# A change to a kernel

A Trainium2 kernel in raw Bass. Each change is traced through the code before it is run; then its result is given, and at the end why.

## The inputs

From the reference program:

~~~python
kernel_name = 'mk_adaln_d1_jaxref_r8_db7c1e'
~~~

The reference program's inputs, by name, type and shape:

~~~text
L0_attn_x: float32 [16, 256, 128]
L0_attn_Wqkv: float32 [128, 384]
L0_attn_bqkv: float32 [384]
L0_attn_Wln: float32 [128, 128]
L0_attn_bln: float32 [128]
L0_ffn_Wqkv: float32 [6, 128, 3072]
L0_ffn_q_scale: float32 [6, 64]
L0_ffn_k_scale: float32 [6, 64]
L0_ffn_Wo: float32 [6, 1024, 128]
L0_ffn_ln_g: float32 [6, 128]
L0_ffn_ln_b: float32 [6, 128]
L0_ffn_W1: float32 [6, 128, 682]
L0_ffn_b1: float32 [6, 682]
L0_ffn_W2: float32 [6, 341, 128]
L0_ffn_b2: float32 [6, 128]
L0_c: float32 [16, 128]
L0_wmod: float32 [128, 768]
~~~

## The kernel

This version passes the check below. Parts that the changes do not touch are left out, as marked.

~~~python
from contextlib import ExitStack
import numpy as np
import concourse.bass as bass
from concourse import mybir
F32 = mybir.dt.float32
BF16 = mybir.dt.bfloat16
ALU = mybir.AluOpType
ACT = mybir.ActivationFunctionType
AX_X = mybir.AxisListType.X
P = 128
BATCH, TOKENS, DIM = 16, 256, 128
DEPTH, HEADS, DIM_HEAD, WINDOW = 6, 16, 64, 32
INNER = HEADS * DIM_HEAD
DIM_INNER = int(DIM * 4 * 2 / 3)
QK_SCALE = 8.0
PAIRS = HEADS // 2
TILES = TOKENS // P
WINDOWS = TOKENS // WINDOW
WPT = P // WINDOW
KEYS = 2 * WINDOW
PADDED = TOKENS + WINDOW
FCHUNKS = -(-DIM_INNER // P)
FSIZE = [min(P, DIM_INNER - P * c) for c in range(FCHUNKS)]
# ... lines 24 to 27 left out
PARTS = 4
# ... lines 29 to 34 left out
CREDIT = 1
A_KIND = [("qk", n) for n in range(13)] + [("turn", 0), ("qk", 13), ("kn", 0), ("qk", 14), ("kn", 1), ("qk", 15),
# ... lines 37 to 48 stand in the diff
        kind = next(k for k in kinds if word.startswith(k))
        rest = word[len(kind):]
# ... lines 51 to 61 stand in the diff
        def sb(name, shape, dt=F32):
            return ctx.enter_context(nc.sbuf_tensor(name, shape, dt))
        def sem(name):
            return ctx.enter_context(nc.semaphore(name))
        score_ps = [ctx.enter_context(nc.psum_tensor(f"score_ps{e}", [P, 512], F32)) for e in range(2)]
        ring_ps = [ctx.enter_context(nc.psum_tensor(f"ring_ps{i}", [P, 512], F32)) for i in range(2)]
        out_ps = [ctx.enter_context(nc.psum_tensor(f"out_ps{e}", [P, 512], F32)) for e in range(2)]
        turn_ps = ctx.enter_context(nc.psum_tensor("turn_ps", [P, 512], F32))
        small_ps = ctx.enter_context(nc.psum_tensor("small_ps", [P, 512], F32))
        norm2_ps = small_ps[:, 0:4 * HEADS].rearrange("p (t n) -> p t n", t=TILES)
        ident = sb("ident", [P, P])
# ... lines 73 to 78 left out
        center = sb("center", [P, P])
        ones_col = sb("ones_col", [P, 1])
# ... lines 81 to 87 stand in the diff
        w2 = sb("w2", [P, FCHUNKS, DIM])
        qk_scales = sb("qk_scales", [P, 4])
# ... lines 90 to 95 left out
        xs = sb("xs", [P, PADDED])
# ... lines 97 to 102 left out
        rk_rest = sb("rk_rest", [P, TILES, HEADS])
        rk_bf = sb("rk_bf", [P, TILES, 3, HEADS], BF16)
# ... lines 105 to 111 stand in the diff
        probs = [sb(f"probs{i}", [P, PAIRS, 2, KEYS]) for i in range(TILES)]
# ... lines 113 to 120 stand in the diff
        xc_sq = sb("xc_sq", [P, TOKENS])
        log_var = sb("log_var", [P, TOKENS])
# ... lines 123 to 125 left out
        gate = sb("gate", [P, FCHUNKS, TOKENS])
        hidden = sb("hidden", [P, FCHUNKS, TOKENS])
# ... lines 128 to 144 stand in the diff
            if len(shape) == 3:
                return view.rearrange("p (a b c) -> p a b c", b=shape[1], c=shape[2])
            return view
# ... lines 148 to 174 left out
        pair_rstd, pair_xn = (qt[1][:, 2 * i:2 * i + 2, :].rearrange("p a c -> p (a c)") for i in range(2))
        x_fin = [qt[h][:, 0:2, :] for h in range(2)]
# ... lines 177 to 182 stand in the diff
        x_landed = sem("x_landed")
        wqkv_landed = sem("wqkv_landed")
        wv_landed = sem("wv_landed")
        scales_landed = sem("scales_landed")
        late_landed = sem("late_landed")
        consts_ready = sem("consts_ready")
        memset_done = sem("memset_done")
        gates_passed = sem("gates_passed")
        wrot_ready, tables_ready = sem("wrot_ready"), sem("tables_ready")
        c_exp, c_dve, c_turned, c_copied, c_mod = (sem(n) for n in ("c_exp", "c_dve", "c_turned", "c_copied", "c_mod"))
        (l_turned, l_x0, l_kept, l_mod, l_mu, l_xc, l_sq, l_var, l_log, l_rstd, l_xn, l_h) = (
            sem("l_" + n) for n in "turned x0 kept mod mu xc sq var log rstd xn h".split())
        (p_qkv, p_mean, p_sq, p_inv, p_n, p_nsq, p_kcol, p_n2, p_norm, p_r, p_qfin, p_qturned, p_qcopied, p_vtok,
         p_kvps, p_kv, p_t2, p_vt2, p_wln, p_branch, p_x1, p_kept) = (
            sem("p_" + n) for n in
            ("qkv mean sq inv n nsq kcol n2 norm r qfin qturned qcopied vtok kvps kv t2 vt2 wln branch x1 "
# ... lines 199 to 212 stand in the diff
                             "log_ready", "rstd_ready", "xg_ready", "w1_ready", "gelu_ready",
                             "hidden_ready", "w2_ready", "x_ready"))
        e_fin, e_turned, e_out, e_mod, out_landed = ([sem(f"{n}{h}") for h in range(2)] for n in
                                                     ("e_fin", "e_turned", "e_out", "e_mod", "out_landed"))
        def at(g, per_batch, n=0):
            return g * per_batch + (CREDIT + n)
        def start_with_credit(eng, *sems):
            for s in sems:
                eng.sem_inc(s, CREDIT)
        def batch(step, g, b, parity, ahead=True, behind=True, b_ahead=None, b_behind=None, new_layer=None):
# ... lines 223 to 230 stand in the diff
                else:
                    step(s, g, b, parity, None)
        def walk(eng, step):
            def middle(g0):
                with eng.Fori(0, BATCH // 2 - 1) as pair:
                    b = pair * 2 + 1
                    batch(step, g0 + b, b, 1)
# ... lines 238 to 244 stand in the diff
                g0 = layer * BATCH
                middle(g0)
# ... lines 247 to 249 left out
            g0 = (DEPTH - 1) * BATCH
            middle(g0)
# ... lines 252 to 258 stand in the diff
            with eng.Fori(0, BATCH - 2) as x:
                body(x + 1, True, True, True)
# ... lines 261 to 264 left out
        def columns(b):
            return bass.ds(b * TOKENS, TOKENS)
# ... lines 267 to 277 stand in the diff
        block = ctx.enter_context(nc.Block())
        @block.sync
        def _(sp):
# ... lines 281 to 293 left out
            with sp.Fori(0, BATCH) as b:
                sp.wait_ge(l_turned, at(b, 1))
                sp.dma_start(x_in[:, :, :], x_dram[bass.ds(b, 1), :, :, :].rearrange("a p t c -> (a p) t c")
                             ).then_inc(x_landed, 16)
            def row(name, layer):
                return t[name][bass.ds(layer, 1)]
            def column(name, layer, lo, hi):
# ... lines 301 to 307 stand in the diff
                    for n, name in enumerate(("L0_ffn_q_scale", "L0_ffn_k_scale")):
                        base = DIM_HEAD * e
                        sp.dma_start(qk_scales[base:base + DIM_HEAD, 2 * n:2 * n + 1],
                                     column(name, layer, 0, DIM_HEAD)).then_inc(scales_landed, 16)
                        sp.dma_start(qk_scales[base:base + HALF, 2 * n + 1:2 * n + 2],
# ... lines 313 to 320 stand in the diff
                             ).then_inc(late_landed, 16)
                sp.dma_start(w1[:, :], row("L0_ffn_W1", layer).rearrange("a p n -> (a p) n")).then_inc(late_landed, 16)
                for c, size in enumerate(FSIZE):
                    sp.dma_start(w2[0:size, c, :], row("L0_ffn_W2", layer)[:, P * c:P * c + size, :]
                                 .rearrange("a p n -> (a p) n")).then_inc(late_landed, 16)
                    for n in range(2):
                        at_ = DIM_INNER * n + P * c
# ... lines 328 to 332 left out
            with sp.Fori(0, BATCH // 4) as four:
                for h in range(2):
                    sp.wait_ge(e_out[h], at(four, 1, 1))
                    sp.dma_start(out_dram[:, bass.ds(four * 4 + 2 * h, 2), :, :],
                                 x_out[h].rearrange("p b (t c) -> p b t c", t=TILES)).then_inc(out_landed[h], 16)
            for h in range(2):
                sp.wait_ge(out_landed[h], 16 * (BATCH // 4) + CREDIT)
        late_per_layer = 2 + 3 * FCHUNKS + 3
# ... lines 341 to 347 stand in the diff
            pool.memset(ones_col[:, :], 1.0)
            for i in range(2):
# ... lines 350 to 361 left out
            def step(s, g, b, parity, layer):
                if s == ("NR", 0):
                    pool.wait_ge(r_ready, at(g, 2, 1))
                    pool.wait_ge(proj_ready, at(g, A_STEPS))
                    alone(pool)
                    pool.tensor_copy(rk_bf[:, :, 0, :], rk[:, :, :]).then_inc(rk_parts, 1)
                    pool.wait_ge(rk_parts, at(g, 4, 1))
                    pool.tensor_tensor(rk_rest[:, :, :], rk[:, :, :], rk_bf[:, :, 0, :], ALU.subtract
                                       ).then_inc(rk_parts, 1)
                    pool.wait_ge(rk_parts, at(g, 4, 2))
                    alone(pool)
                    pool.tensor_copy(rk_bf[:, :, 1, :], rk_rest[:, :, :]).then_inc(rk_parts, 1)
# ... lines 374 to 379 stand in the diff
                    pool.wait_ge(wqkv_landed, layer * 16 + 16)
                    alone(pool)
                    pool.wait_ge(scales_landed, layer * (16 * scales_per_layer) + 16 * scales_per_layer)
                    alone(pool)
                    for n in range(4):
                        last = pool.tensor_scalar(tables[:, n // 2, n % 2, :], rotary[:, n, :],
                                                  qk_scales[:, n:n + 1], None, ALU.mult)
                    last.then_inc(tables_ready, 1)
                    for a in range(2):
                        last = pool.tensor_copy(w_halves(wrot, 0)[:, :, a, :], w_halves(wqkv, 0)[:, :, 1 - a, :])
                    last.then_inc(wrot_ready, 1)
                kind, n = A_KIND[s[1]]
                if kind == "qk":
                    pool.wait_ge(prod_ready, at(g, QK_STEPS, n + 1))
                    if n == 0:
                        pool.wait_ge(kn_ready, at(g, KN_STEPS))
                    dst = k_raw[:, n, :] if n < PAIRS else qt[parity][:, n - PAIRS, :]
                    pool.tensor_tensor(dst, prod[n % 2][:, 0, :], prod[n % 2][:, 1, :], ALU.add
                                       ).then_inc(rot_ready, 1)
# ... lines 399 to 405 stand in the diff
            nc.scalar.activation(cond_e[:, :], cond[:, :], ACT.Exp, bias=zero_col[0:BATCH, :], scale=-1.0
                                 ).then_inc(c_exp, 1)
# ... lines 408 to 462 left out
            act.wait_ge(x_ready, at(BATCH, 1))
            def step(s, g, b, parity, layer):
                kind = s[0]
                if kind == "A":
                    what, n = A_KIND[s[1]]
                    if what == "qk":
                        act.wait_ge(prod_ready, at(g, QK_STEPS, n + 1))
# ... lines 470 to 479 stand in the diff
                    act.wait_ge(r_ready, at(g, 2, half))
                    nc.scalar.activation(norms_[:, :, HEADS * half:HEADS * (half + 1)],
                                         norm2[:, :, HEADS * half:HEADS * (half + 1)], ACT.Sqrt,
                                         bias=zero_col[:, :], scale=QK_SCALE ** -2 if half else 1.0
                                         ).then_inc(norms_ready, 1)
                    if half:
                        nc.scalar.preload_act_table_set(LN_EXP_SET)
                if kind == "E":
# ... lines 488 to 495 stand in the diff
                            last = nc.scalar.activation(
                                probs[i][:, j, e, :], score_ps[e][:, KEYS * j:KEYS * (j + 1)], ACT.Exp,
                                bias=neg_max[:, h:h + 1], scale=rq[parity][:, i, h:h + 1],
                                accum_out=sums[i][:, h:h + 1])
# ... lines 500 to 505 stand in the diff
                    nc.scalar.activation(xc_sq[:, :], out_ps[1][:, 0:TOKENS], ACT.Square, bias=zero_col[:, :]
                                         ).then_inc(xcsq_ready, 1)
                if kind == "VAR":
                    act.wait_ge(var_ready, at(g, 1, 1))
                    nc.scalar.activation(log_var[:, :], out_ps[0][:, TOKENS:2 * TOKENS], ACT.Ln, bias=ln_eps[:, :]
                                         ).then_inc(log_ready, 1)
                    act.wait_ge(log_ready, at(g, 1, 1))
# ... lines 513 to 515 left out
                if kind == "W1":
                    c = s[1]
                    size = FSIZE[c]
# ... lines 519 to 525 left out
            with act.Fori(0, BATCH // 4) as four:
                for h in range(2):
                    act.wait_ge(e_turned[h], at(four, 1, 1))
                    act.wait_ge(out_landed[h], four * 16 + CREDIT)
                    nc.scalar.activation(x_out[h].rearrange("p b n -> p (b n)"), end_ps[h][:, :], ACT.Copy
# ... lines 531 to 538 stand in the diff
            dve.wait_ge(consts_landed, 16 * n_consts)
            dve.wait_ge(memset_done, 1)
# ... lines 541 to 644 left out
            def step(s, g, b, parity, layer):
                kind = s[0]
                if kind == "XS":
                    if layer is not None:
                        dve.wait_ge(wqkv_landed, layer * 16 + 16)
                        alone(dve)
                        for a in range(2):
                            last = V.tensor_copy(w_halves(wrot, INNER)[:, :, a, :],
                                                 w_halves(wqkv, INNER)[:, :, 1 - a, :])
# ... lines 654 to 660 stand in the diff
                                    ).then_inc(xs_ready, 1)
                if kind == "A":
                    what, n = A_KIND[s[1]]
                    if s[1] == 0 and layer is not None:
                        dve.wait_ge(tables_ready, at(layer, 1, 1))
                    if what == "qk":
                        dve.wait_ge(proj_ready, at(g, A_STEPS, s[1] + 1))
# ... lines 668 to 672 left out
                    if what == "turn":
                        dve.wait_ge(proj_ready, at(g, A_STEPS, s[1] + 1))
                        turn = bank_of(s)[0:3 * HEADS, 0:TOKENS // 2].bitcast(BF16)
                        V.tensor_copy(rkt[:, :], turn).then_inc(rkt_ready, 1)
                    if what == "kn":
                        dve.wait_ge(proj_ready, at(g, A_STEPS, s[1] + 1))
                        dve.wait_ge(rot_ready, at(g, QK_STEPS, PAIRS))
# ... lines 680 to 688 stand in the diff
                    dve.wait_ge(norm2_ready, at(g, QK_STEPS, PAIRS * (half + 1)))
                    dve.wait_ge(norms_ready, at(g, 2, half))
                    V.tensor_scalar(norm2[:, :, heads], norm2_ps[:, :, heads], NORM_EPS2, None, ALU.max
                                    ).then_inc(clamped, 1)
                if kind == "NR" and s[1] == 1:
                    dve.wait_ge(norms_ready, at(g, 2, 2))
                    V.reciprocal(rq[parity][:, :, :], norms_[:, :, HEADS:2 * HEADS]).then_inc(r_ready, 1)
# ... lines 696 to 699 left out
                if kind == "S" and s[2] == 1:
                    i = s[1]
                    dve.wait_ge(s_ready, at(g, TILES, i + 1))
# ... lines 703 to 705 left out
                    last.then_inc(max_ready, 1)
                    dve.wait_ge(max_ready, at(g, TILES, i + 1))
                    dve.wait_ge(r_ready, at(g, 2, 2))
# ... lines 709 to 741 stand in the diff
                        V.tensor_tensor(b1_full[0:size, :, c0:c1], sums_[0:size, :, c0:c1],
                                        b1[0:size, :, c0:c1], ALU.add)
                if kind == "WO":
                    dve.wait_ge(wo_ready, at(g, 1, 1))
                    dve.wait_ge(cen_ready, at(g, 1))
# ... lines 747 to 757 left out
                if kind == "W1":
                    c = s[1]
                    size = FSIZE[c]
# ... lines 761 to 771 left out
            with dve.Fori(0, BATCH // 4) as four:
                for h in range(2):
# ... lines 774 to 780 left out
                    for n in range(2):
                        b = four * 4 + (2 * h + n)
                        last = V.scalar_tensor_tensor(out=x_fin[h][:, n, :], in0=x_all[:, columns(b)],
                                                      scalar=mod_b[:, 2 * h + n:2 * h + n + 1],
                                                      in1=x1_all[:, columns(b)], op0=ALU.mult, op1=ALU.add)
# ... lines 786 to 792 stand in the diff
            pe.wait_ge(consts_landed, 16 * n_consts)
            pe.wait_ge(memset_done, 1)
            pe.wait_ge(consts_ready, 1)
            pe.wait_ge(c_dve, 3)
            pe.transpose(small_ps[:, 0:BATCH], cond[:, :], ident[0:BATCH, 0:BATCH]).then_inc(c_turned, 1)
# ... lines 798 to 802 left out
            def first_body(i, first, attend, second):
# ... lines 804 to 851 left out
                mm(out_ps[0][:, 0:TOKENS], kv[:, :], q_fin_t[:, :], start=False, stop=True).then_inc(p_t2, 1)
                pe.wait_ge(p_vt2, at(i, 1, 1))
                mm(turn_ps[:, 0:TOKENS], w_ln[:, :], vt2[:, :], start=True, stop=True).then_inc(p_wln, 1)
            first_block(pe, first_body)
            def bank_free(g, s):
# ... lines 857 to 863 stand in the diff
                r = RING.index(s)
                if r >= 2:
                    read_out(g, RING[r - 2])
# ... lines 867 to 874 stand in the diff
                    pe.wait_ge(rkt_ready, at(g, 1, 1))
            def norms(g, n):
                pe.wait_ge(sq_ready, at(g, QK_STEPS, n + 1))
                if n % PAIRS == 0:
                    pe.wait_ge(clamped, at(g, 2, n // PAIRS))
# ... lines 880 to 884 left out
            def step(s, g, b, parity, layer):
                kind = s[0]
                if kind == "A":
# ... lines 888 to 905 left out
                    if what == "turn":
# ... lines 907 to 912 left out
                        last.then_inc(proj_ready, 1)
                    if what == "kn":
                        pe.wait_ge(rkt_ready, at(g, 1, 1))
                        for a in range(2):
                            last = mm(ring[:, TOKENS * a:TOKENS * (a + 1)], head_sel_bf[:, 2 * n + a, :], rkt[:, :],
                                      start=True, stop=True)
                        last.then_inc(proj_ready, 1)
# ... lines 920 to 935 stand in the diff
                        pe.wait_ge(exp_ready, at(g, TILES * PARTS, PARTS * i))
# ... lines 937 to 939 left out
                    if i == 0:
                        pe.wait_ge(kn_ready, at(g, KN_STEPS, KN_STEPS // 2 * (half + 1)))
                        pe.wait_ge(rot_ready, at(g, QK_STEPS, PAIRS + PAIRS // 2 * (half + 1)))
                        alone(pe)
                    for j in range(PAIRS // 2 * half, PAIRS // 2 * (half + 1)):
                        for w in range(WPT):
                            for e in range(2):
                                q0 = P * i + WINDOW * w
                                last = mm(score_ps[e][WINDOW * w:WINDOW * (w + 1), KEYS * j:KEYS * (j + 1)],
                                          qt[parity][64 * e:64 * e + 64, j, q0:q0 + WINDOW],
                                          kt[parity][64 * e:64 * e + 64, j, q0:q0 + KEYS],
# ... lines 951 to 1002 stand in the diff
                            last = mm(out_ps[1][0:size, FCHUNKS * n + c:FCHUNKS * n + c + 1], w1[:, col:col + size],
                                      ln_vecs[:, 1:2], start=True, stop=True)
                    last.then_inc(b1_turned, 1)
                if kind == "CEN":
                    pe.wait_ge(xs1_ready, at(g, 1, 1))
                    mm(out_ps[1][:, 0:TOKENS], center[:, :], xs1[:, :], start=True, stop=True).then_inc(cen_ready, 1)
# ... lines 1009 to 1013 left out
                if kind == "W1":
                    c = s[1]
                    size = FSIZE[c]
                    pe.wait_ge(xg_ready, at(g, 1, 1))
                    if c >= 2:
                        pe.wait_ge(hidden_ready, at(g, FCHUNKS, c - 1))
# ... lines 1020 to 1022 left out
                                  start=True, stop=True)
# ... lines 1024 to 1030 stand in the diff
                    last.then_inc(w2_ready, 1)
            walk(pe, step)
# ... lines 1033 to 1042 left out
def shape_constants():
    half = np.arange(0, DIM_HEAD, 2, dtype=np.float32)
# ... lines 1045 to 1090 left out
~~~

## The check

Each version is built for the chip and then run in the instruction-level simulator with its race detector on. The run must end, and the outputs must be finite and agree with the reference within bounds. A version can fail by a data race, a semaphore race, a deadlock, NaN or inf, wrong values, a read of memory that it has not written, or a refusal by the build. The simulator fills memory that was never written with NaN and refuses most reads of bytes that still belong to an earlier tile. The race detector takes semaphore waits and drains, with what follows from them, as order. Queue order serves between TensorE's matmuls and transposes, except in the row-tile case below; on another engine it does not order a compute instruction's write after an earlier compute instruction's read, whatever the distance. It also counts as data races, when nothing orders them, two engines on one PSUM bank and 32-partition quadrant, reads included; two matmuls from different row tiles of one tiling mode into one bank and quadrant; and two Pool instructions in which different Q7 cores both read or both write the same 16 partitions, the cores being counted from each operand's start partition. A wait on an engine's compute instruction covers its earlier compute instructions. Most reads of SBUF or PSUM bytes last written under another tensor's name are refused, padding included.

## Change 1, to the kernel above

~~~diff
--- before.py
+++ after.py
@@ -37,12 +37,12 @@
                                            ("kn", 2), ("kn", 3)]
 A_STEPS = len(A_KIND)
 SCHEDULE = """
-S00 S01 E00 WO V1 E01 V4 CEN E02 V3 VAR V6 V5 E03 V7 W10 XS W11 S10 W12 A0 S11 A1 W2 E10 A2 T00 E11
-A3 T01 A4 PV00 E12 E13 PV01 TS A5 T10 A6 T11 A7 PV10 A8 OT00 A9 NC0 PV11 NS0 A10 NR0 A11 OT01 A12
-A13 OT10 A14 A15 A16 A17 A18 A19 AV0 A20 OT11 NL AV2 NC1 NS1 NR1
+S00 S01 E00 WO XS E01 A0 CEN E02 A1 A2 E03 VAR PN00 PN01 A3 T00 W10 S10 T01 W11 S11 A4 W12 Y00 A5 E10 A6 Y01 W2 E11 A7
+E12 A8 PN10 E13 T10 A9 PN11 TS XW0 A10 T11 NC0 NS0 NR0 A11 Y10 XW1 A12 Y11 A13 A14 A15 A16 A17 A18 A19 A20 NL NC1 NS1
+NR1
 """
 def steps_of(text):
-    kinds = ("PV", "OT", "AV", "NL", "TS", "WO", "CEN", "VAR", "W1", "XS", "W2", "NC", "NS", "NR", "S", "V", "E", "T",
+    kinds = ("PN", "XW", "NL", "TS", "WO", "CEN", "VAR", "W1", "XS", "W2", "NC", "NS", "NR", "S", "Y", "E", "T",
              "A")
     steps = []
     for word in text.split():
@@ -51,11 +51,13 @@
         steps.append((kind, int(rest)) if kind == "A" else (kind, *(int(c) for c in rest)))
     return steps
 SCHEDULE = steps_of(SCHEDULE)
-RING = ([("V", s[1]) if s[0] == "AV" else s for s in SCHEDULE
-         if s[0] == "AV" or s[0] == "A" and A_KIND[s[1]][0] != "kn"] + [s for s in SCHEDULE if s[0] == "V"])
-V_ORDER = [s[1] for s in RING if s[0] == "V"]
+RING = [s for s in SCHEDULE if s[0] == "XW" or s[0] == "A" and A_KIND[s[1]][0] != "kn"]
+XW_ORDER = [s[1] for s in RING if s[0] == "XW"]
+TURNS = [s for s in SCHEDULE if s[0] == "T"]
+Y_ORDER = [s for s in SCHEDULE if s[0] == "Y"]
+TURNS_BEFORE_W2 = len([s for s in SCHEDULE[:SCHEDULE.index(("W2",))] if s[0] == "T"])
 assert len(RING) % 2 == 1
-AHEAD = ("XS", "A", "AV", "NL", "NC", "NS", "NR")
+AHEAD = ("XS", "XW", "A", "NL", "NC", "NS", "NR")
 BEHIND = ("WO", "CEN", "VAR", "W1", "W2")
 def build(nc, t):
     with ExitStack() as ctx:
@@ -81,7 +83,10 @@
         ones_row = sb("ones_row", [1, P])
         biases = sb("biases", [P, 2])
         ln_eps, zero_col = (biases[:, i:i + 1] for i in range(2))
-        wqkv = sb("wqkv", [P, 3 * INNER])
+        wqkv = sb("wqkv", [P, 2 * INNER])
+        wv = sb("wv", [P, INNER])
+        wv_t = sb("wv_t", [P, PAIRS, DIM])
+        w_fold = sb("w_fold", [P, PAIRS, 2, DIM])
         wrot = sb("wrot", [P, 2 * INNER])
         wo = sb("wo", [P, PAIRS, DIM])
         w1 = sb("w1", [P, 2 * DIM_INNER])
@@ -105,7 +110,7 @@
         rkt = sb("rkt", [3 * HEADS, TOKENS], BF16)
         qt = [sb(f"qt{i}", [P, PAIRS, TOKENS]) for i in range(2)]
         kt = [sb(f"kt{i}", [P, PAIRS, PADDED]) for i in range(2)]
-        v2 = [sb(f"v2_{i}", [P, WINDOWS, PAIRS * DIM_HEAD]) for i in range(2)]
+        x_win = [sb(f"x_win{i}", [P, WINDOWS, DIM]) for i in range(2)]
         rq = [sb(f"rq{i}", [P, TILES, HEADS]) for i in range(2)]
         row_max = sb("row_max", [P, PAIRS, 2])
         neg_max = sb("neg_max", [P, HEADS])
@@ -113,8 +118,7 @@
         sums = [sb(f"sums{i}", [P, HEADS]) for i in range(TILES)]
         inv_sums = [sb(f"inv_sums{i}", [P, PAIRS, 2]) for i in range(TILES)]
         pt = sb("pt", [P, PAIRS, P])
-        att = [sb(f"att{i}", [P, PAIRS, 2, DIM_HEAD]) for i in range(TILES)]
-        att_t = sb("att_t", [P, PAIRS, TOKENS])
+        ctx_t = [sb(f"ctx_t{i}", [P, PAIRS, 2, TOKENS]) for i in range(2)]
         x1 = sb("x1", [P, TOKENS])
         xs1 = sb("xs1", [P, TOKENS])
         xc = sb("xc", [P, TOKENS])
@@ -128,17 +132,16 @@
         cond = sb("cond", [BATCH, DIM])
         cond_e = sb("cond_e", [BATCH, DIM])
         cond_t = sb("cond_t", [P, BATCH])
-        wmod = sb("wmod", [P, 6 * DIM])
         mod = sb("mod", [P, BATCH, 6])
         mod_b = sb("mod_b", [P, 6])
         carved = [0]
         def carve(parts, *shape):
             size = int(np.prod(shape))
-            room = WINDOWS * PAIRS * DIM_HEAD
+            room = HEADS * TOKENS
             if carved[0] < room < carved[0] + size:
                 carved[0] = room
             at_ = carved[0] % room
-            view = v2[carved[0] // room][0:parts, :, :].rearrange("p w n -> p (w n)")[:, at_:at_ + size]
+            view = ctx_t[carved[0] // room][0:parts, :, :, :].rearrange("p j e c -> p (j e c)")[:, at_:at_ + size]
             carved[0] += size
             if len(shape) == 2:
                 return view.rearrange("p (a b) -> p a b", b=shape[1])
@@ -177,6 +180,7 @@
         x_out = [qt[h][:, 2:4, :] for h in range(2)]
         end_ps = (turn_ps, small_ps)
         mod_a = carve(P, BATCH, 6)
+        wmod = carve(P, 6 * DIM)
         mask = carve(P, TILES, KEYS)
         head_sel = carve(3 * HEADS, PAIRS, P)
         consts_landed = sem("consts_landed")
@@ -199,14 +203,17 @@
              "kept").split())
         xs_ready, proj_ready, prod_ready, sq_ready, rot_ready, norm2_ready = (
             sem(n) for n in ("xs_ready", "proj_ready", "prod_ready", "sq_ready", "rot_ready", "norm2_ready"))
-        wrot_k_ready, rk_parts, b1_turned, v_made = (
-            sem(n) for n in ("wrot_k_ready", "rk_parts", "b1_turned", "v_made"))
-        clamped, norms_ready, r_ready, rkt_ready, kn_ready, v_even_ready, v_odd_ready = (
-            sem(n) for n in ("clamped", "norms_ready", "r_ready", "rkt_ready", "kn_ready", "v_even_ready",
-                             "v_odd_ready"))
-        s_ready, max_ready, nb_ready, exp_ready, inv_ready, turned, turned_copied, pv_ready, att_ready = (
-            sem(n) for n in ("s_ready", "max_ready", "nb_ready", "exp_ready", "inv_ready", "turned", "turned_copied",
-                             "pv_ready", "att_ready"))
+        wrot_k_ready, rk_parts, b1_turned, win_turned, win_ready = (
+            sem(n) for n in ("wrot_k_ready", "rk_parts", "b1_turned", "win_turned", "win_ready"))
+        clamped, norms_ready, r_ready, rkt_ready, kn_ready = (
+            sem(n) for n in ("clamped", "norms_ready", "r_ready", "rkt_ready", "kn_ready"))
+        wv_turned, wv_even_copied, wv_odd_copied, fold_made, fold_even_ready, fold_odd_ready = (
+            sem(n) for n in ("wv_turned", "wv_even_copied", "wv_odd_copied", "fold_made", "fold_even_ready",
+                             "fold_odd_ready"))
+        s_ready, max_ready, nb_ready, exp_ready, inv_ready, scaled, turned, turned_copied = (
+            sem(n) for n in ("s_ready", "max_ready", "nb_ready", "exp_ready", "inv_ready", "scaled", "turned",
+                             "turned_copied"))
+        y_made, y_even_ready, y_odd_ready = (sem(n) for n in ("y_made", "y_even_ready", "y_odd_ready"))
         (wo_ready, x1_ready, xs1_ready, cen_ready, xcsq_ready, var_ready, log_ready, rstd_ready,
          xg_ready, w1_ready, gelu_ready, hidden_ready, w2_ready, x_ready) = (
             sem(n) for n in ("wo_ready", "x1_ready", "xs1_ready", "cen_ready", "xcsq_ready", "var_ready",
@@ -223,8 +230,7 @@
             for s in SCHEDULE:
                 if s[0] in AHEAD:
                     if ahead:
-                        step(("V", s[1]) if s[0] == "AV" else s, g + 1, b + 1 if b_ahead is None else b_ahead,
-                             1 - parity, new_layer)
+                        step(s, g + 1, b + 1 if b_ahead is None else b_ahead, 1 - parity, new_layer)
                 elif s[0] in BEHIND:
                     if behind:
                         step(s, g - 1, b - 1 if b_behind is None else b_behind, 1 - parity, None)
@@ -238,7 +244,7 @@
                     batch(step, g0 + b + 1, b + 1, 0)
             for s in SCHEDULE:
                 if s[0] in AHEAD:
-                    step(("V", s[1]) if s[0] == "AV" else s, 0, 0, 0, 0)
+                    step(s, 0, 0, 0, 0)
             batch(step, 0, 0, 0, behind=False)
             step(("B1",), 0, 0, 0, 0)
             with eng.Fori(0, DEPTH - 1) as layer:
@@ -252,7 +258,7 @@
             batch(step, g0 + (BATCH - 1), BATCH - 1, 1, ahead=False)
             for s in SCHEDULE:
                 if s[0] in BEHIND:
-                    step(s, g0 + (BATCH - 1), BATCH - 1, 1, None)
+                    step(("W2", "end") if s[0] == "W2" else s, g0 + (BATCH - 1), BATCH - 1, 1, None)
         def first_block(eng, body):
             body(-1, True, False, False)
             body(0, True, True, False)
@@ -267,11 +273,18 @@
         def w_halves(w, col):
             return w[:, col:col + INNER].rearrange("p (h a c) -> p h a c", a=2, c=HALF)
         def turn_index(s):
-            return [x for x in SCHEDULE if x[0] in ("T", "OT")].index(s)
+            return TURNS.index(s)
         def bank_of(s):
             if s in RING:
                 return ring_ps[RING.index(s) % 2]
             return out_ps[A_KIND[s[1]][1] % 2]
+        def y_bank(e):
+            return out_ps[e][:, :].rearrange("p (w j q) -> p w j q", w=2, j=PAIRS)
+        def y_slot(parity, i, half, e):
+            t0 = P * i + 2 * WINDOW * half
+            return ctx_t[parity][:, :, e, t0:t0 + 2 * WINDOW].rearrange("p j (w q) -> p w j q", w=2)
+        def fold_bank(e):
+            return out_ps[e][:, :].rearrange("p (j c) -> p j c", c=DIM)
         def alone(eng):
             eng.sem_inc(gates_passed, 1)
         n_consts = 14
@@ -301,7 +314,7 @@
                 return row(name, layer)[:, lo:hi].rearrange("a (p o) -> (a p) o", o=1)
             with sp.Fori(0, DEPTH) as layer:
                 sp.wait_ge(proj_ready, at(layer * BATCH, A_STEPS))
-                sp.dma_start(wqkv[:, 0:2 * INNER], row("L0_ffn_Wqkv", layer)[:, :, 0:2 * INNER]
+                sp.dma_start(wqkv[:, :], row("L0_ffn_Wqkv", layer)[:, :, 0:2 * INNER]
                              .rearrange("a p n -> (a p) n")).then_inc(wqkv_landed, 16)
                 sp.wait_ge(tables_ready, at(layer, 1))
                 for e in range(2):
@@ -313,8 +326,8 @@
                                      column(name, layer, HALF, DIM_HEAD)).then_inc(scales_landed, 16)
                         sp.dma_start(qk_scales[base + HALF:base + DIM_HEAD, 2 * n + 1:2 * n + 2],
                                      column(name, layer, 0, HALF)).then_inc(scales_landed, 16)
-                sp.wait_ge(v_made, at(layer * BATCH, WINDOWS))
-                sp.dma_start(wqkv[:, 2 * INNER:3 * INNER], row("L0_ffn_Wqkv", layer)[:, :, 2 * INNER:3 * INNER]
+                sp.wait_ge(wv_turned, at(layer, 2))
+                sp.dma_start(wv[:, :], row("L0_ffn_Wqkv", layer)[:, :, 2 * INNER:3 * INNER]
                              .rearrange("a p n -> (a p) n")).then_inc(wv_landed, 16)
                 sp.wait_ge(x_ready, at(layer * BATCH + BATCH, 1))
                 sp.dma_start(wo[:, :, :], row("L0_ffn_Wo", layer).rearrange("a (j p) n -> (a p) j n", p=P)
@@ -341,7 +354,7 @@
         scales_per_layer = 12
         @block.gpsimd
         def _(pool):
-            start_with_credit(pool, l_kept, p_kept, rk_parts, rot_ready, tables_ready, wrot_ready)
+            start_with_credit(pool, l_kept, p_kept, rk_parts, rot_ready, tables_ready, wrot_ready, scaled)
             pool.memset(xs[:, :], 0.0)
             pool.memset(xs1[:, :], 0.0)
             pool.memset(mean_ones[:, :], 1.0 / DIM)
@@ -374,6 +387,13 @@
                     pool.wait_ge(rk_parts, at(g, 4, 3))
                     pool.tensor_tensor(rk_bf[:, :, 2, :], rk_rest[:, :, :], rk_bf[:, :, 1, :], ALU.subtract
                                        ).then_inc(rk_parts, 1)
+                if s[0] == "PN":
+                    i, c = s[1], s[2]
+                    pool.wait_ge(inv_ready, at(g, 2 * TILES, 2 * i + c + 1))
+                    pairs = slice(4 * c, 4 * c + 4)
+                    pool.tensor_tensor(probs[i][:, pairs, :, :], probs[i][:, pairs, :, :],
+                                       inv_sums[i][:, pairs, :].rearrange("p j (e o) -> p j e o", o=1)
+                                       .to_broadcast([P, 4, 2, KEYS]), ALU.mult).then_inc(scaled, 1)
                 if s[0] != "A":
                     return
                 if s[1] == 0 and layer is not None:
@@ -399,7 +419,7 @@
             walk(pool, step)
         @block.scalar
         def _(act):
-            start_with_credit(act, sq_ready, norms_ready, v_even_ready, exp_ready, xcsq_ready, log_ready, rstd_ready,
+            start_with_credit(act, sq_ready, norms_ready, y_odd_ready, exp_ready, wv_odd_copied, fold_odd_ready, xcsq_ready, log_ready, rstd_ready,
                               gelu_ready, l_x0, l_sq, l_log, l_rstd, p_sq, p_nsq, p_norm, p_qcopied, p_vtok, p_vt2,
                               *e_out, *out_landed)
             act.wait_ge(consts_landed, 16 * n_consts)
@@ -470,10 +490,12 @@
                         act.wait_ge(norm2_ready, at(g, QK_STEPS, max(n + 1 - SQUARES, 0)))
                         nc.scalar.activation(square[n % SQUARES][:, :], bank_of(s)[:, 0:TOKENS], ACT.Square,
                                              bias=zero_col[:, :]).then_inc(sq_ready, 1)
-                if kind == "V" and s[1] % 2 == 0:
-                    act.wait_ge(v_made, at(g, WINDOWS, V_ORDER.index(s[1]) + 1))
-                    nc.scalar.activation(v2[parity][:, s[1], :], bank_of(s)[:, :], ACT.Copy
-                                         ).then_inc(v_even_ready, 1)
+                if kind == "Y":
+                    i, half = s[1], s[2]
+                    act.wait_ge(y_made, at(g, 2 * TILES, Y_ORDER.index(s) + 1))
+                    if i == 0 and half == 0:
+                        act.wait_ge(wo_ready, at(g, 1))
+                    nc.scalar.activation(y_slot(parity, i, half, 1), y_bank(1), ACT.Copy).then_inc(y_odd_ready, 1)
                 if kind == "NS":
                     half = s[1]
                     act.wait_ge(clamped, at(g, 2, half + 1))
@@ -488,8 +510,8 @@
                     i, part = s[1], s[2]
                     if part == 0:
                         act.wait_ge(nb_ready, at(g, TILES, i + 1))
-                        act.wait_ge(turned, at(g, 8))
-                        act.wait_ge(inv_ready, at(g, TILES))
+                        act.wait_ge(turned, at(g, 2 * TILES))
+                        act.wait_ge(inv_ready, at(g, 2 * TILES))
                     for j in range(2 * part, 2 * part + 2):
                         for e in range(2):
                             h = 2 * j + e
@@ -500,6 +522,13 @@
                     last.then_inc(exp_ready, 1)
                 if kind == "TS":
                     nc.scalar.preload_act_table_set(SQRT_SET)
+                if kind == "B1":
+                    act.wait_ge(wv_turned, at(layer, 2, 2))
+                    nc.scalar.activation(wv_t[:, 4:8, :], fold_bank(1), ACT.Copy).then_inc(wv_odd_copied, 1)
+                    for k in range(2):
+                        act.wait_ge(fold_made, at(layer, 2, k + 1))
+                        nc.scalar.activation(w_fold[:, 4 * k:4 * k + 4, 1, :], fold_bank(1), ACT.Copy
+                                             ).then_inc(fold_odd_ready, 1)
                 if kind == "CEN":
                     act.wait_ge(cen_ready, at(g, 1, 1))
                     act.wait_ge(var_ready, at(g, 1))
@@ -531,8 +560,8 @@
                                          ).then_inc(e_out[h], 1)
         @block.vector
         def _(dve):
-            start_with_credit(dve, r_ready, v_odd_ready, p_r, xs_ready, prod_ready, clamped, rkt_ready, kn_ready,
-                              max_ready, nb_ready, inv_ready, turned_copied, att_ready, x1_ready, xs1_ready, xg_ready,
+            start_with_credit(dve, r_ready, y_even_ready, win_ready, wv_even_copied, fold_even_ready, p_r, xs_ready, prod_ready, clamped, rkt_ready, kn_ready,
+                              max_ready, nb_ready, inv_ready, turned_copied, x1_ready, xs1_ready, xg_ready,
                               wrot_k_ready, hidden_ready, x_ready, l_mod, l_xc, l_xn, l_h, p_mean, p_inv, p_n, p_n2,
                               p_qfin, p_kv, p_branch, p_x1, *e_fin, *e_mod)
             V = nc.vector
@@ -654,7 +683,7 @@
                         last.then_inc(wrot_k_ready, 1)
                     dve.wait_ge(x_ready, at(g, 1, 1))
                     dve.wait_ge(proj_ready, at(g, A_STEPS))
-                    dve.wait_ge(v_made, at(g, WINDOWS))
+                    dve.wait_ge(win_turned, at(g, 2))
                     V.tensor_scalar(xs[0:64, WINDOW:PADDED], x_all[0:64, columns(b)], 1.0, None, ALU.mult)
                     V.tensor_scalar(xs[64:P, WINDOW + 1:PADDED],
                                     x_all[64:P, bass.ds(b * TOKENS, TOKENS - 1)], 1.0, None, ALU.mult
@@ -680,9 +709,11 @@
                         V.tensor_tensor(kt[parity][:, 2 * n:2 * n + 2, WINDOW:PADDED], k_raw[:, 2 * n:2 * n + 2, :],
                                         bank_of(s)[:, :].rearrange("p (a c) -> p a c", a=2), ALU.mult
                                         ).then_inc(kn_ready, 1)
-                if kind == "V" and s[1] % 2 == 1:
-                    dve.wait_ge(v_made, at(g, WINDOWS, V_ORDER.index(s[1]) + 1))
-                    V.tensor_copy(v2[parity][:, s[1], :], bank_of(s)[:, :]).then_inc(v_odd_ready, 1)
+                if kind == "XW":
+                    half = s[1]
+                    dve.wait_ge(win_turned, at(g, 2, XW_ORDER.index(half) + 1))
+                    V.tensor_copy(x_win[parity][:, 4 * half:4 * half + 4, :],
+                                  bank_of(s)[:, :].rearrange("p (w c) -> p w c", c=DIM)).then_inc(win_ready, 1)
                 if kind == "NC":
                     half = s[1]
                     heads = slice(HEADS * half, HEADS * (half + 1))
@@ -709,33 +740,31 @@
                     V.scalar_tensor_tensor(out=neg_max[:, :], in0=row_max[:, :, :].rearrange("p j e -> p (j e)"),
                                            scalar=-1.0, in1=rq[parity][:, i, :], op0=ALU.mult, op1=ALU.mult
                                            ).then_inc(nb_ready, 1)
-                if kind in ("T", "OT"):
+                if kind == "PN":
+                    i, c = s[1], s[2]
+                    dve.wait_ge(exp_ready, at(g, TILES * PARTS, PARTS * i + 2 * (c + 1)))
+                    V.reciprocal(inv_sums[i][:, 4 * c:4 * c + 4, :].rearrange("p j e -> p (j e)"),
+                                 sums[i][:, 8 * c:8 * c + 8]).then_inc(inv_ready, 1)
+                if kind == "T":
                     i, c = s[1], s[2]
                     k = turn_index(s)
-                    dve.wait_ge(turned, at(g, 8, k + 1))
-                    src = turn_ps[:, :].rearrange("p (j c) -> p j c", c=P)
-                    if kind == "T":
-                        if c == 0:
-                            dve.wait_ge(pv_ready, at(g, TILES, i))
-                        dst = pt[:, 4 * c:4 * c + 4, :]
-                    else:
-                        if i == 0 and c == 0:
-                            dve.wait_ge(wo_ready, at(g, 1))
-                        dst = att_t[:, 4 * c:4 * c + 4, P * i:P * (i + 1)]
-                    V.tensor_copy(dst, src).then_inc(turned_copied, 1)
-                if kind == "PV" and s[2] == 1:
-                    i = s[1]
-                    dve.wait_ge(exp_ready, at(g, TILES * PARTS, PARTS * (i + 1)))
-                    V.reciprocal(inv_sums[i][:, :, :].rearrange("p j e -> p (j e)"), sums[i][:, :]
-                                 ).then_inc(inv_ready, 1)
-                    dve.wait_ge(inv_ready, at(g, TILES, i + 1))
-                    dve.wait_ge(pv_ready, at(g, TILES, i + 1))
-                    for e in range(2):
-                        last = V.tensor_tensor(
-                            att[i][:, :, e, :], out_ps[e][:, :].rearrange("p (j d) -> p j d", d=DIM_HEAD),
-                            inv_sums[i][:, :, e:e + 1].to_broadcast([P, PAIRS, DIM_HEAD]), ALU.mult)
-                    last.then_inc(att_ready, 1)
+                    dve.wait_ge(turned, at(g, 2 * TILES, k + 1))
+                    if c == 0:
+                        dve.wait_ge(y_made, at(g, 2 * TILES, 2 * i))
+                    V.tensor_copy(pt[:, 4 * c:4 * c + 4, :], turn_ps[:, :].rearrange("p (j c) -> p j c", c=P)
+                                  ).then_inc(turned_copied, 1)
+                if kind == "Y":
+                    i, half = s[1], s[2]
+                    dve.wait_ge(y_made, at(g, 2 * TILES, Y_ORDER.index(s) + 1))
+                    if i == 0 and half == 0:
+                        dve.wait_ge(wo_ready, at(g, 1))
+                    V.tensor_copy(y_slot(parity, i, half, 0), y_bank(0)).then_inc(y_even_ready, 1)
                 if kind == "B1":
+                    dve.wait_ge(wv_turned, at(layer, 2, 1))
+                    V.tensor_copy(wv_t[:, 0:4, :], fold_bank(0)).then_inc(wv_even_copied, 1)
+                    for k in range(2):
+                        dve.wait_ge(fold_made, at(layer, 2, k + 1))
+                        V.tensor_copy(w_fold[:, 4 * k:4 * k + 4, 0, :], fold_bank(0)).then_inc(fold_even_ready, 1)
                     dve.wait_ge(b1_turned, at(layer, 1, 1))
                     sums_ = out_ps[1][:, 0:2 * FCHUNKS].rearrange("p (n c) -> p n c", n=2)
                     for c0, c1, size in ((0, FCHUNKS - 1, P), (FCHUNKS - 1, FCHUNKS, FSIZE[-1])):
@@ -786,7 +815,7 @@
                     last.then_inc(e_fin[h], 1)
         @block.tensor
         def _(pe):
-            start_with_credit(pe, v_made, proj_ready, norm2_ready, s_ready, turned, pv_ready, wo_ready, cen_ready,
+            start_with_credit(pe, win_turned, wv_turned, fold_made, proj_ready, norm2_ready, s_ready, turned, y_made, wo_ready, cen_ready,
                               b1_turned, var_ready, w1_ready, w2_ready, l_turned, l_mu, l_var, p_qkv, p_kcol,
                               p_qturned, p_kvps, p_t2, p_wln, *e_turned)
             mm = nc.tensor.matmul
@@ -857,7 +886,8 @@
                 if s not in RING:
                     n = A_KIND[s[1]][1]
                     if n < 2:
-                        pe.wait_ge(att_ready, at(g, TILES))
+                        pe.wait_ge(y_even_ready, at(g, 2 * TILES))
+                        pe.wait_ge(y_odd_ready, at(g, 2 * TILES))
                     else:
                         pe.wait_ge(kn_ready, at(g, KN_STEPS, n - 1))
                     return
@@ -867,8 +897,8 @@
                 elif not (isinstance(g, int) and g == 0):
                     read_out(g - 1, RING[-1 - r])
             def read_out(g, s):
-                if s[0] == "V":
-                    pe.wait_ge(v_odd_ready if s[1] % 2 else v_even_ready, at(g, WINDOWS // 2, s[1] // 2 + 1))
+                if s[0] == "XW":
+                    pe.wait_ge(win_ready, at(g, 2, XW_ORDER.index(s[1]) + 1))
                 elif A_KIND[s[1]][0] == "qk":
                     pe.wait_ge(sq_ready, at(g, QK_STEPS, A_KIND[s[1]][1] + 1))
                 else:
@@ -920,16 +950,14 @@
                 if kind == "NL":
                     norms(g, QK_STEPS - 2)
                     norms(g, QK_STEPS - 1)
-                if kind == "V":
-                    n = s[1]
-                    if layer is not None:
-                        pe.wait_ge(wv_landed, layer * 16 + 16)
+                if kind == "XW":
+                    half = s[1]
                     bank_free(g, s)
-                    heads = wqkv[:, 2 * INNER:3 * INNER].rearrange("p (j e d) -> p j e d", e=2, d=DIM_HEAD)
-                    for e in range(2):
-                        last = mm(bank_of(s)[64 * e:64 * e + KEYS, :], xs[:, WINDOW * n:WINDOW * n + KEYS],
-                                  heads[:, :, e, :], start=True, stop=True)
-                    last.then_inc(v_made, 1)
+                    for w in range(4):
+                        n = WINDOW * (4 * half + w)
+                        window = xs[:, n:n + KEYS].rearrange("p (o k) -> p o k", o=1).to_broadcast([P, 2, KEYS])
+                        last = pe.transpose(bank_of(s)[:, P * w:P * (w + 1)], window, ident[:, :])
+                    last.then_inc(win_turned, 1)
                 if kind == "S":
                     i, half = s[1], s[2]
                     if half == 0:
@@ -951,52 +979,66 @@
                                           start=False, stop=True, skip_group_check=True)
                     if half == 1:
                         last.then_inc(s_ready, 1)
-                if kind in ("T", "OT"):
+                if kind == "T":
                     i, c = s[1], s[2]
                     k = turn_index(s)
-                    if k == 0:
+                    if k == TURNS_BEFORE_W2:
                         pe.wait_ge(x_ready, at(g, 1, BATCH))
-                    pe.wait_ge(turned_copied, at(g, 8, k))
-                    if kind == "T":
-                        pe.wait_ge(exp_ready, at(g, TILES * PARTS, PARTS * i + 2 * (c + 1)))
-                        src = probs[i]
-                    else:
-                        pe.wait_ge(att_ready, at(g, TILES, i + 1))
-                        src = att[i]
+                    pe.wait_ge(turned_copied, at(g, 2 * TILES, k))
+                    pe.wait_ge(scaled, at(g, 2 * TILES, 2 * i + c + 1))
                     for j in range(4):
                         last = pe.transpose(turn_ps[:, P * j:P * (j + 1)],
-                                            src[:, 4 * c + j, :, :].rearrange("p e k -> p (e k)"), ident[:, :])
+                                            probs[i][:, 4 * c + j, :, :].rearrange("p e k -> p (e k)"), ident[:, :])
                     last.then_inc(turned, 1)
-                if kind == "PV":
+                if kind == "Y":
                     i, half = s[1], s[2]
-                    pe.wait_ge(turned_copied, at(g, 8, turn_index(("T", i, half)) + 1))
-                    if half == 0:
-                        pe.wait_ge(v_even_ready, at(g, WINDOWS // 2, WINDOWS // 2))
-                        pe.wait_ge(v_odd_ready, at(g, WINDOWS // 2, WINDOWS // 2))
-                        pe.wait_ge(att_ready, at(g, TILES, i))
-                        if i == 0:
-                            pe.wait_ge(hidden_ready, at(g, FCHUNKS))
+                    k = Y_ORDER.index(s)
+                    pe.wait_ge(turned_copied, at(g, 2 * TILES, 2 * i + 2))
+                    if k == 0:
+                        pe.wait_ge(win_ready, at(g, 2, 2))
+                        pe.wait_ge(hidden_ready, at(g, FCHUNKS))
+                    pe.wait_ge(y_even_ready, at(g, 2 * TILES, k))
+                    pe.wait_ge(y_odd_ready, at(g, 2 * TILES, k))
                     alone(pe)
-                    for j in range(PAIRS // 2 * half, PAIRS // 2 * (half + 1)):
-                        for w in range(WPT):
-                            for e in range(2):
-                                last = mm(out_ps[e][WINDOW * w:WINDOW * (w + 1), DIM_HEAD * j:DIM_HEAD * (j + 1)],
-                                          pt[64 * e:64 * e + 64, j, WINDOW * w:WINDOW * (w + 1)],
-                                          v2[parity][64 * e:64 * e + 64, WPT * i + w,
-                                                     DIM_HEAD * j:DIM_HEAD * (j + 1)],
-                                          start=True, stop=True, skip_group_check=True)
-                    if half == 1:
-                        last.then_inc(pv_ready, 1)
+                    for w in range(2):
+                        for e in range(2):
+                            q0 = WINDOW * (2 * half + w)
+                            last = mm(out_ps[e][:, TOKENS * w:TOKENS * (w + 1)],
+                                      x_win[parity][64 * e:64 * e + KEYS, WPT * i + 2 * half + w, :],
+                                      pt[64 * e:64 * e + KEYS, :, q0:q0 + WINDOW], start=True, stop=True)
+                    last.then_inc(y_made, 1)
                 if kind == "WO":
-                    pe.wait_ge(turned_copied, at(g, 8, 8))
-                    pe.wait_ge(att_ready, at(g, TILES, TILES))
-                    for j in range(PAIRS):
-                        last = mm(out_ps[0][:, 0:TOKENS], wo[:, j, :], att_t[:, j, :], start=(j == 0),
-                                  stop=(j == PAIRS - 1))
+                    pe.wait_ge(y_even_ready, at(g, 2 * TILES, 2 * TILES))
+                    pe.wait_ge(y_odd_ready, at(g, 2 * TILES, 2 * TILES))
+                    for h in range(HEADS):
+                        last = mm(out_ps[0][:, 0:TOKENS], w_fold[:, h // 2, h % 2, :], ctx_t[parity][:, h // 2, h % 2, :],
+                                  start=(h == 0), stop=(h == HEADS - 1))
                     last.then_inc(wo_ready, 1)
                 if kind == "B1":
                     pe.wait_ge(late_landed, layer * (16 * late_per_layer) + 16 * late_per_layer)
+                    pe.wait_ge(wv_landed, layer * 16 + 16)
                     pe.wait_ge(kn_ready, at(g + 1, KN_STEPS, KN_STEPS))
+                    for e in range(2):
+                        for j in range(4):
+                            last = pe.transpose(out_ps[e][:, P * j:P * (j + 1)],
+                                                wv[:, P * (4 * e + j):P * (4 * e + j + 1)], ident[:, :])
+                        last.then_inc(wv_turned, 1)
+                    pe.wait_ge(wv_even_copied, at(layer, 1, 1))
+                    pe.wait_ge(wv_odd_copied, at(layer, 1, 1))
+                    for k in range(2):
+                        if k:
+                            pe.wait_ge(fold_even_ready, at(layer, 2, k))
+                            pe.wait_ge(fold_odd_ready, at(layer, 2, k))
+                        alone(pe)
+                        for j in range(4):
+                            for e in range(2):
+                                last = mm(out_ps[e][:, DIM * j:DIM * (j + 1)],
+                                          wv_t[64 * e:64 * e + 64, 4 * k + j, :],
+                                          wo[64 * e:64 * e + 64, 4 * k + j, :], start=True, stop=True)
+                        last.then_inc(fold_made, 1)
+                    pe.wait_ge(fold_even_ready, at(layer, 2, 2))
+                    pe.wait_ge(fold_odd_ready, at(layer, 2, 2))
+                    alone(pe)
                     for n in range(2):
                         for c, size in enumerate(FSIZE):
                             col = DIM_INNER * n + P * c
@@ -1024,7 +1066,10 @@
                     last.then_inc(w1_ready, 1)
                 if kind == "W2":
                     pe.wait_ge(hidden_ready, at(g, FCHUNKS, FCHUNKS))
-                    pe.wait_ge(turned_copied, at(g, 8, 8))
+                    if len(s) > 1:
+                        pe.wait_ge(turned_copied, at(g, 2 * TILES, 2 * TILES))
+                    else:
+                        pe.wait_ge(turned_copied, at(g + 1, 2 * TILES, TURNS_BEFORE_W2))
                     for c, size in enumerate(FSIZE):
                         last = mm(turn_ps[:, 0:TOKENS], w2[0:size, c, :], hidden[0:size, c, :], start=(c == 0),
                                   stop=(c == FCHUNKS - 1))
~~~

### Trace

1. The diff, hunk by hunk.
 - SCHEDULE: PV, OT, AV and V go; PN, XW and Y arrive; NC0 moves. RING, TURNS, Y_ORDER, TURNS_BEFORE_W2 and AHEAD follow.
 - Buffers: wqkv shrinks to 2*INNER; wv, wv_t, w_fold, x_win and ctx_t are added; v2, att and att_t go; wmod is carved from ctx_t.
 - Semaphores: win_*, wv_*, fold_*, scaled and y_* replace the v_*, pv and att ones, with credits per engine.
 - SP: the wv load waits on wv_turned. Pool: PN scales probs.
 - ACT: Y odd copies and the B1 folds. DVE: XW, PN, T, Y, B1.
 - PE: XW, T, Y, WO, the B1 fold and the W2 wait.

2. Parsing and ring. "W2" gives `("W2",)`, so `SCHEDULE.index(("W2",))` works. The turns run T00, T01, W2, T10, T11, so TURNS_BEFORE_W2 = 2. RING holds 16 qk, one turn and two XW: 19, odd. XW0 has r=10, XW1 r=13. A11 has r=12 and waits through `read_out` for XW0's win_ready. Across batches, r=0 waits for RING[18], also bank 0. The ring closes.

3. Shapes. XW writes four [128,128] blocks, 512 columns, one bank. Y writes w=0,1 at 256 columns into out_ps[e]; the moving operand is 8 x 32. In Y, row tile e always goes to bank e, so its two row tiles never share one. The fold computes wv_t[64e..] (dim) against wo[64e..], head 2j+e, and WO contracts dim over 16 heads: the same algebra as before. XW's transpose takes a [P,2,64] step-0 operand; the Trainium skill does not say whether the builder's transpose accepts it.

4. Space. Added: wv_t 4096, w_fold 8192, x_win 8192 bytes per partition. Removed: att 8192, att_t 8192, wmod 3072. ctx_t equals v2, and wv replaces a third of wqkv. Net +1024 bytes; the total cannot be formed because allocations are left out. The carve's total is also partly unseen.

5. Does Pool's PN race? It waits `inv_ready` 2i+c+1, which DVE raises after exp parts up to 2(c+1). Pairs 4c..4c+3 are exactly those parts, while later exps write other pairs. T waits `scaled`, and the next batch's E waits `turned` at(g, 4). All operands start at partition 0 on Pool. Those waits order it.

6. turn_ps sharing. W2 for g-1 waits turned_copied at(g, 4, 2), after T01. T10 (k=2) waits x_ready at(g,1,16) = g+17, the value that W2 of g-1 produces. At g=0 it is 17, the first block's total. The end form waits for all four copies. T00 at g=0 follows ACT's `act.wait_ge(x_ready, at(BATCH, 1))` by way of exp and scaled. No gap is visible.

7. out_ps sharing. Y00 waits hidden_ready at(g, 3), every chunk of g-1. kn 0 and 1 wait y_even and y_odd at(g+1, 4). WO in the next batch follows S01, which waits for all kn_ready. In B1, the transposes follow kn_ready, each fold follows the copies out, and b1 follows the last fold copies. Every reuse has its wait.

8. New buffers' reuse. pt: T c=0 waits y_made at(g,4,2i). ctx_t: Y00's copies wait wo_ready at(g,1). x_win[parity]: the copy waits win_turned, a PE increment after Y of the earlier batch. w_fold: the copies wait fold_made, which follows all earlier WO. The wv load waits wv_turned at(layer,2), after the preceding B1's transposes. xs: XS waits win_turned at(g,2). These hold.

9. Is the new engine order free of cycles? T00 needs PN00, which needs E01; all precede it. T10 needs PN10, which needs E11, and x_ready from W2; both come earlier. The moved NC0 needs more care, since PE's `norms` waits on it: `if n % PAIRS == 0: pe.wait_ge(clamped, at(g, 2, n // PAIRS))`. For n=8 this is at(g,2,1), so NC0 of that same g must have run on DVE.

10. Where does PE issue norms(8)? The call inside the A step is left out. The printed NL step issues only QK_STEPS-2 and QK_STEPS-1, so norms 0..13 belong to earlier steps. One norm per qk step at a lag of two fits: qk n issues norms(n-2), ending at qk 15 with 13. The passing order `A9 NC0 PV11 NS0 A10` fits as well: A9 issues norms(7), NC0 waits for norm2_ready 8, and A10 issues norms(8).

11. The new order is `XW0 A10 T11 NC0 NS0 NR0 A11`. With that lag PE in A10 reaches norms(8) and waits for clamped at(g,2,1). DVE finishes A10 at best, then meets T11 before NC0: `dve.wait_ge(turned, at(g, 2 * TILES, k + 1))` with k=3. That fourth `turned` is incremented by PE's T11, queued behind A10. PE waits for NC0, NC0 sits behind DVE's T11, and DVE's T11 waits for PE's T11. Neither can advance.

12. Could another engine break it? `clamped` is incremented only in DVE's NC step, and `turned` only in PE's T; the credit of 1 is already counted in at(). In the prologue there is no T step, so its norms pass; the first stop would come in batch g=0 while handling g=1. A lag of three at n=8 would escape, since norms(8) would then fall in A11; the NL step's pair argues against that.

13. Second half: norms(14) and (15) are in NL, and NC1 follows NL, with no T between. That order is sound.

14. Ranking. The data paths, banks and buffer reuses carry waits. The fault most likely met is the PE/DVE cycle at A10, T11 and NC0, certain on every schedule if the lag is two; the exact call is unseen. The broadcast transpose and the unformed space total are lesser doubts. The forecast is a deadlock.

Verdict before the run: it deadlocks (chance of passing: 40 in 100).

### Result

The version was refused by the build.

~~~text
AssertionError: matmul: the stationary operand (lhsT) lowers to [[288, 128], [0, 2], [1, 64]], which must be a [K, M] pattern with exactly one free dimension (got 3 dims including the partition dim); slice or rearrange lhsT so its free dims merge (the compiler back end: "RHS AP can only have one free dimension")
  line 816, in build: @block.tensor
  line 1077, in _: walk(pe, step)
  line 247, in walk: step(s, 0, 0, 0, 0)
  line 959, in step: last = pe.transpose(bank_of(s)[:, P * w:P * (w + 1)], window, ident[:, :])
~~~

## Trying a fix

The build refuses the XW transpose at line 959, reached from the prologue's walk with batch 0. The data operand of `pe.transpose` is the stationary one, and it may have one free dimension. `window` comes from `.to_broadcast([P, 2, KEYS])`, so it lowers to 128 partitions of step 288, a step of 0 counted twice, and 64 keys. Steps 0 and 1 cannot merge. Step 3 raised this operand only as a doubt. The change's `window` line set it off. A repair has to supply a stationary operand with one free dimension, here a plain 64-column window, and still put the keys on partitions 0 to 63 and 64 to 127, where Y reads both copies. Two matmuls per window against `ident` do so, with the stationary slice and output halves that the removed V step used. The other new stationary operands have one free dimension.

~~~diff
--- before.py
+++ after.py
@@ -956,6 +956,7 @@
                     for w in range(4):
                         n = WINDOW * (4 * half + w)
-                        window = xs[:, n:n + KEYS].rearrange("p (o k) -> p o k", o=1).to_broadcast([P, 2, KEYS])
-                        last = pe.transpose(bank_of(s)[:, P * w:P * (w + 1)], window, ident[:, :])
+                        for e in range(2):
+                            last = mm(bank_of(s)[64 * e:64 * e + KEYS, P * w:P * (w + 1)], xs[:, n:n + KEYS],
+                                      ident[:, :], start=True, stop=True)
                     last.then_inc(win_turned, 1)
                 if kind == "S":
~~~

Each stationary operand is now a 64-column slice, and the two outputs fill all 128 partitions, so `win_turned` and the copy into `x_win` keep their meaning and counts. Both matmuls use all 128 rows, so no second row tile enters the bank. The refusal should go. It may have hidden the cycle of steps 10 to 12 through A10, T11 and NC0, which rests on a left-out call, and the space total is still unformed. These weigh heavily. Chance of passing: 48 in 100.

The patched version deadlocked.

~~~text
DeadlockException: Deadlock detected!
simulate(): machine quiescent with 14 timeline(s) still parked — deadlock:
  Core 0: DVE waits for PE, PE waits for DVE.
  The program has branches, so an instruction said to be still to come may never run.
  Core 0: DVE is stuck at I-3236 (TensorCopy, kernel.py:754): turned (Sem178) is 4 and must be >= 5. PE I-5823 (Matmult, kernel.py:991) would add 1, but comes 6 instructions after I-5816, where PE is stuck; 28 more instructions would add to it.
  Core 0: PE is stuck at I-5816 (Matmult, kernel.py:911): clamped (Sem161) is 3 and must be >= 4. DVE I-3239 (TensorScalarPtr, kernel.py:722) would add 1, but comes 2 instructions after I-3236, where DVE is stuck; 13 more instructions would add to it.
[cut]
~~~

### A second try, on top of the first

The first fault is gone: the build accepts XW, and the deadlock of steps 10 and 11, which it hid, now shows. It stops in batch g=0, whose AHEAD steps work on batch 1. PE I-5816 sits in A10's norms(8) and wants `clamped` at `at(1, 2, 1)` = 4, while the credit and batch 0 give 3. DVE reaches NC0, I-3239, only after T11's copy I-3236, which wants `turned` at `at(0, 4, 4)` = 5 and has 4. PE's T11, I-5823, is queued behind I-5816. The change's order `A10 T11 NC0` closes the cycle. While T11 stays behind A10, NC0 has to precede T11 on DVE. Before A10, its place in the passing kernel, norms 0 to 7 are already issued and it waits for nothing in A10. NC1 has no T step before it after NL.

~~~diff
--- before.py
+++ after.py
@@ -39,5 +39,5 @@
 SCHEDULE = """
 S00 S01 E00 WO XS E01 A0 CEN E02 A1 A2 E03 VAR PN00 PN01 A3 T00 W10 S10 T01 W11 S11 A4 W12 Y00 A5 E10 A6 Y01 W2 E11 A7
-E12 A8 PN10 E13 T10 A9 PN11 TS XW0 A10 T11 NC0 NS0 NR0 A11 Y10 XW1 A12 Y11 A13 A14 A15 A16 A17 A18 A19 A20 NL NC1 NS1
+E12 A8 PN10 E13 T10 A9 PN11 TS XW0 NC0 A10 T11 NS0 NR0 A11 Y10 XW1 A12 Y11 A13 A14 A15 A16 A17 A18 A19 A20 NL NC1 NS1
 NR1
 """
~~~

NC0 now needs only norms that PE issues by A9, and it raises `clamped` before DVE meets T11, so PE leaves A10 and turns the last probabilities. NC0 is no RING or T step, so every index and count stays. NS0 and NR0 keep their places. The build passed and the space fits. What remains is a race or wrong value that the deadlock hid, in the fold, the carved views or the final batches; the traced waits cover the printed ones. Chance of passing: 73 in 100.

The patched version passed the check.

The patch cures both faults for the check; it was not run on a chip. It gives up the single transpose per window and NC0's place behind T11. The first run tested the XW hunk alone, and only the second tested NC0's move. That norms(8) is called in A10, and norms 0 to 7 by A9, is inferred, because the calling lines are left out; the instruction order and the pass agree with it.

## Why change 1 failed

Two rules bear on this change: the first decides its result, and the second the deadlock that the refusal hid. First, a TensorE transpose is `in.T @ identity`, so its input is the stationary operand and keeps to one free dimension; the Trainium skill's TensorE page gives the formula, and the assertion gives the limit. Before the change, the V step passed a plain slice of `xs` as stationary and its rearranged view `heads[:, :, e, :]` as moving.

Second, each engine takes its instructions in program order here, so an increment cannot come from behind a wait that needs it. The old schedule, `A9 NC0 PV11 NS0 A10`, kept NC0 ahead of A10, and its T11 stood before A7, so no turn stood between A10 and NC0.

On a chip. The build refuses this version, so no program exists and nothing reaches a chip.

The trace in hindsight. Step 3 reached the operand and left open whether the transpose takes it, without asking which role the view plays. As the stationary operand its dims follow from PADDED = 288 and the broadcast to [P, 2, 64], and the `"p e k -> p (e k)"` of the probs transposes showed the usual form. The last step then ranked this as a lesser doubt, although a refusal while the block is built comes before any deadlock in a run.

Steps 10 to 12 hold: once the refusal was gone, the run stopped in that cycle, in the batch that step 12 named. Their lag was inferred, because the calling lines are left out, so "certain" was rightly made conditional on it. The forecast of a deadlock named a real fault, but not the one that this version meets first.

To carry over. When a change feeds a broadcast or rearranged view to a TensorE transpose or as lhsT, write out its [step, count] list and check that the free dims merge into one; a step of 0 with a count above 1 does not merge with a step of 1. Ask what the build refuses before ranking what a run would meet. When a step moves, check that nothing queued ahead of its increment waits, directly or through other engines, for work that stands behind the wait for that increment.
